# A change to a kernel

A Trainium2 kernel in raw Bass. Each change is traced through the code before it is run; then its result is given, and at the end why.

## The inputs

From the reference program:

~~~python
kernel_name = 'mk_gps_d1_gnn_r8_a1f707'
~~~

The reference program's inputs, by name, type and shape:

~~~text
x: float32 [1250, 512]
src: int32 [40000]
dst: int32 [40000]
edge_attr_20: float32 [40000, 20]
edge_attr_3: float32 [40000, 3]
edge_weight: float32 [40000]
L0_gnn_W_in2f_s: float32 [128, 128]
L0_gnn_W_in2f_v: float32 [128, 128]
L0_gnn_Wf1: float32 [20, 128]
L0_gnn_bf1: float32 [128]
L0_gnn_Wf2: float32 [128, 768]
L0_gnn_bf2: float32 [768]
L0_gnn_W1_s: float32 [256, 128]
L0_gnn_W1_v: float32 [256, 128]
L0_gnn_W2_s: float32 [128, 128]
L0_gnn_W2_v: float32 [128, 128]
L0_mix_Wq: float32 [512, 512]
L0_mix_bq: float32 [512]
L0_mix_Wk: float32 [512, 512]
L0_mix_bk: float32 [512]
L0_mix_Wv: float32 [512, 512]
L0_mix_bv: float32 [512]
L0_mix_Wo: float32 [512, 512]
L0_mix_bo: float32 [512]
L0_mix_gamma: float32 [512]
L0_mix_beta: float32 [512]
L0_ffn_router_w: float32 [8, 512]
L0_ffn_w_gate: float32 [8, 512, 1024]
L0_ffn_w_up: float32 [8, 512, 1024]
L0_ffn_w_down: float32 [8, 1024, 512]
~~~

## The kernel

This version passes the check below. Parts that the changes do not touch are left out, as marked.

~~~python
from contextlib import ExitStack
import concourse.bass as bass
from concourse import mybir
import numpy as np
F32 = mybir.dt.float32
BF16 = mybir.dt.bfloat16
I32 = mybir.dt.int32
U32 = mybir.dt.uint32
ALU = mybir.AluOpType
ACT = mybir.ActivationFunctionType
AX = mybir.AxisListType
P = 128
N, D = 1250, 512
NC_, CR = 10, 125
DJ = D // P
E = 40000
EP, EC = 125, 320
assert EP * EC == E
EF = E // P
# ... lines 20 to 28 left out
NG = -(-N // P)
# ... lines 30 to 55 left out
EX, HID = 8, 1024
# ... lines 57 to 69 left out
C_ID, C_TRI, C_IOTA = 0, P, 2 * P
# ... lines 71 to 74 left out
NKEEP = C_RANK + P
# ... lines 76 to 85 left out
def constants():
    c = np.zeros((P, NCONST), np.float32)
    c[:, C_ID:C_ID + P] = np.eye(P)
    c[:, C_TRI:C_TRI + P] = np.triu(np.ones((P, P)), 1)
# ... lines 90 to 117 left out
        self.eng, self.sem, self.n = eng, sem, 0
# ... lines 119 to 125 left out
def gps_layer(nc, t, out):
    ctx = ExitStack()
    with ctx:
        def sb(name, shape, dt=F32):
            return ctx.enter_context(nc.sbuf_tensor(name, shape, dt))
        def sem(name):
            return ctx.enter_context(nc.semaphore(name))
        table = nc.dram_tensor("node_table", (N, D), F32, kind="Internal").ap()
        edge_list = nc.dram_tensor("edge_list", (NT * P, RECW), F32, kind="Internal").ap()
        z_rows = nc.dram_tensor("z_rows", (N + P, D), F32, kind="Internal").ap()
        slot_list = nc.dram_tensor("slot_list", ((NBLK + 1) * BLK, 2), F32, kind="Internal").ap()
        acc = nc.dram_tensor("out_sums", (N + P, D), F32, kind="Internal").ap()
        psum = ctx.enter_context(nc.psum_tensor("psum", [P, 8 * 512], F32))
        bank = [psum[:, i * 512:(i + 1) * 512] for i in range(8)]
        const = sb("const", [P, NKEEP])
        ident = const[:, C_ID:C_ID + P]
        xrow = sb("xrow", [P, NC_, D])
# ... lines 143 to 156 left out
        bias = sb("bias", [P, D])
        wf2 = sb("wf2", [P, D])
        w_in = sb("w_in", [P, 2, P])
        w1 = sb("w1", [P, 4, P])
        w2 = sb("w2", [P, 2, P])
        routw = sb("routw", [P, DJ, EX])
        rout_v = sb("rout_v", [P, 3, EX])
        rout_s2, rout_v2 = sb("rout_s2", [P, EX]), sb("rout_v2", [P, 2, 3, EX])
        x_log = sb("x_log", [P, NC_, EX])
        passed, front_over, edges_over, w_scaled = sem("passed"), sem("front_over"), sem("edges_over"), sem("node_weights")
# ... lines 167 to 182 left out
        blocks = ctx.enter_context(ExitStack())
        block = blocks.enter_context(nc.Block())
        with ExitStack() as inner:
            def sbi(name, shape, dt=F32):
                return inner.enter_context(nc.sbuf_tensor(name, shape, dt))
# ... lines 188 to 226 left out
            ks = sbi("ks", [P, 2, D])
            x_space = sbi("x_space", [P, DJ * N + NC_ * D])
            xT = x_space[:, 0:DJ * N].rearrange("p (m n) -> p m n", m=DJ)
            xn = x_space[:, DJ * N:].rearrange("p (c d) -> p c d", c=NC_)
            wq, wk, wv, wo = (sbi(n, [P, DJ, D]) for n in ("wq", "wk", "wv", "wo"))
            rows = sbi("rows", [P, 5, D])
# ... lines 233 to 237 left out
            ke = spare[:, DJ * N:DJ * N + 2 * D].rearrange("p (a d) -> p a d", a=2)
            kt_ = sbi("kt_", [P, 2, D])
# ... lines 240 to 301 left out
            if True:
                @block.sync
                def _(sp):
                    flat = lambda n: t[n].rearrange("p t -> (p t)")
                    main = lambda n: flat(n)[0:P * EF].rearrange("(p t) -> p t", t=EF)
                    last = lambda n: flat(n)[P * EF:E].rearrange("(p t) -> p t", t=1)
# ... lines 308 to 310 left out
                    sp.dma_start(to_i[:ELAST, EF:EK], last("src")).then_inc(load_s, 16)
                    sp.dma_start(sconst[:], t["consts"][:, NKEEP:]).then_inc(load_c, 16)
                    sp.dma_start(const[:], t["consts"][:, 0:NKEEP]).then_inc(load_c, 16)
# ... lines 314 to 326 left out
                    sp.dma_start(from_i[:ELAST, EF:EK], last("dst")).then_inc(load_e, 16)
                    for c in range(NC_):
                        sp.dma_start(xrow[:CR, c, :], t["x"][c * CR:(c + 1) * CR, :]).then_inc(load_x, 16)
# ... lines 330 to 332 left out
                    for u in range(NQ):
# ... lines 334 to 338 left out
                        if u == KEYS_IN:
# ... lines 340 to 342 left out
                            for i, n in enumerate(("bk", "bv", "bo", "gamma", "beta")):
                                sp.dma_start(rows[:, i, :], t[n].to_broadcast([P, D])).then_inc(load_m, 16)
                        if u == ZEROS_OUT:
                            sp.wait_ge(quad_mm, u)
                            sp.dma_start(z_rows[N:N + P, :], zeros[:, 0:D]).then_inc(zeros_out, 16)
                            sp.dma_start(acc[N:N + P, :], zeros[:, 0:D]).then_inc(zeros_out, 16)
                            sp.wait_ge(dump_made, 1)
                            sp.dma_start(slot_list.rearrange("(p b) o -> p (b o)", p=P), dump[:].rearrange("p b o -> p (b o)")).then_inc(zeros_out, 16)
                        if u == QUERIES_IN:
# ... lines 352 to 355 left out
                            sp.dma_start(bias[:], t["bf2"].to_broadcast([P, D])).then_inc(load_w, 16)
                            sp.dma_start(wf2[:], t["wf2"]).then_inc(load_w, 16)
                            sp.dma_start(w1[:, 0:2, :], t["w1s"]).then_inc(load_w, 16)
                            sp.dma_start(w1[:, 2:4, :], t["w1v"]).then_inc(load_w, 16)
                            sp.dma_start(w2[:, 0, :], t["L0_gnn_W2_s"]).then_inc(load_w, 16)
                            sp.dma_start(w2[:, 1, :], t["L0_gnn_W2_v"]).then_inc(load_w, 16)
# ... lines 362 to 408 left out
                def _(pe):
# ... lines 410 to 432 left out
                    def turn_x(c):
# ... lines 434 to 438 left out
                        for j in range(DJ):
                            src = xn[:CR, c, 0:P] if j == 0 else xn[:CR, c, P + j - 1:D:3]
                            ins = nc.tensor.transpose(bank[c % 2][:, j * CR:(j + 1) * CR], src, const[:CR, C_ID:C_ID + CR])
# ... lines 442 to 471 left out
                    def kv_sums(c):
                        pe.wait_ge(v_rows, c + 1)
                        pe.wait_ge(ks_rows, c + 1)
                        for g in range(DJ):
                            ins = nc.tensor.matmul(bank[4 + g // 2][:, (g % 2) * 256:(g % 2) * 256 + P + 1], ks[:CR, c % 2, g * P:(g + 1) * P],
                                                   vs[:CR, c % 2, g, 0:P + 1], start=(c == 0 and g % 2 == 0), stop=(c == NC_ - 1),
                                                   skip_group_check=True)
# ... lines 479 to 502 left out
                    def turn_o(c):
# ... lines 504 to 508 left out
                        for j in range(DJ):
                            ins = nc.tensor.transpose(bank[2][:, j * CR:(j + 1) * CR], ao[:CR, c % 2, j * P:(j + 1) * P],
                                                      const[:CR, C_ID:C_ID + CR])
# ... lines 512 to 520 left out
                    def fold(n_):
                        pe.wait_ge(w_scaled, n_ + 1)
                        if n_ == 0:
                            for k, w in enumerate((w1[:, 2, :], w1[:, 3, :], w2[:, 0, :])):
                                nc.tensor.transpose(bank[4][:, k * P:(k + 1) * P], w, ident)
                            for j in range(DJ):
                                ins = nc.tensor.matmul(bank[5][:, 0:EX], const[:, C_ONE:C_ONE + P], routw[:, j, :], start=(j == 0), stop=(j == DJ - 1))
                        elif n_ == 1:
                            for a in range(2):
                                nc.tensor.matmul(bank[4][:, a * P:(a + 1) * P], w1T[:, a * P:(a + 1) * P], w2[:, 1, :], start=True, stop=True)
                            nc.tensor.matmul(bank[5][:, 0:2 * P], w2[:, 1, :], w1T, start=True, stop=True)
# ... lines 532 to 537 left out
                    def turn_final(c):
                        pe.wait_ge(x_final, c + 1)
                        pe.wait_ge(o_turned, min(c + 2, NC_))
                        for j in range(DJ):
                            ins = nc.tensor.transpose(bank[2][:, j * CR:(j + 1) * CR], xrow[:CR, c, j * P:(j + 1) * P], const[:CR, C_ID:C_ID + CR])
                        ins.then_inc(x_turned, 1)
                    def final_logits(c):
                        pe.wait_ge(x_cols, c + 1)
                        pe.wait_ge(o_norm, min(c + 3, NC_))
                        for j in range(DJ):
                            ins = nc.tensor.matmul(bank[0][:CR, 132 + c * EX:132 + (c + 1) * EX], xc[:, c % 2, j, :], routw[:, j, :],
                                                   start=(j == 0), stop=(j == DJ - 1), skip_group_check=True)
# ... lines 550 to 559 left out
                    nc.tensor.matmul(bank[MM][:, 328:328 + 3 * NB], const[:P // 2, C_ONE:C_ONE + P], diag[:].rearrange("p a b -> p (a b)"),
# ... lines 561 to 566 left out
                    for u in range(NQ):
# ... lines 568 to 573 left out
                        if u == SORT_AT + 1:
                            pe.wait_ge(ranked, 1)
                            nc.tensor.matmul(bank[MM][:, 0:3 * NB], const[:P // 2, C_ONE:C_ONE + P], sorted_[:].rearrange("p a b -> p (a b)"),
# ... lines 577 to 622 left out
                def _(act):
# ... lines 624 to 698 left out
                    nc.scalar.copy(tri_b[:], const[:, C_TRI:C_TRI + P])
# ... lines 700 to 737 left out
                def _(dve):
                    link = dve_chain.on(dve)
                    def weights_a(g):
# ... lines 741 to 747 left out
                        nc.vector.tensor_reduce(rn[:, g % 2, 0:n_], rsq[:, 0:n_], AX.X, ALU.add).then_inc(sq_done, 1)
# ... lines 749 to 758 left out
                    def equal(u):
                        iota = const[:, C_IOTA:C_IOTA + W].unsqueeze(1)
# ... lines 761 to 790 left out
                    def ranks():
                        h_ = P // 2
                        iota = const[:h_, C_IOTA:C_IOTA + NB]
                        own = const[:h_, C_TILE:C_TILE + 1]
# ... lines 795 to 797 left out
                        link(nc.vector.tensor_reduce(rank[:], beats[:], AX.X, ALU.add))
# ... lines 799 to 802 left out
                    def tables_a():
# ... lines 804 to 807 left out
                        link(nc.vector.tensor_reduce(ns[:], ng, AX.X, ALU.max))
# ... lines 809 to 816 left out
                        for j in range(SCOLS):
                            s = const[:, C_TILE + j:C_TILE + j + 1].to_broadcast([P, NG])
# ... lines 819 to 822 left out
                        link(nc.vector.tensor_reduce(tb[:, TS, :], past[:], AX.X, ALU.add))
                    def tables_b():
                        for j in range(SCOLS):
                            pick = inside[:, j, :].unsqueeze(1).to_broadcast([P, TS, NG])
                            link(nc.vector.tensor_tensor(spread[:], tile0[:].rearrange("p g j -> p j g"), pick, ALU.mult))
                            link(nc.vector.tensor_reduce(t_lo[:, j, :], spread[:], AX.X, ALU.add))
                            link(nc.vector.tensor_tensor(spread[:], tile1[:].rearrange("p g j -> p j g"), pick, ALU.mult))
                            link(nc.vector.tensor_reduce(t_hi[:, j, :], spread[:], AX.X, ALU.add))
                        s = const[:, C_TILE:C_TILE + SCOLS].unsqueeze(2).to_broadcast([P, SCOLS, TS])
# ... lines 832 to 837 left out
                    def constants_in(c):
                        dve.wait_ge(table_mm, NC_)
                        nc.vector.tensor_tensor(xn[:CR, c, :], xn[:CR, c, :], rows[:CR, 2, :], ALU.add).then_inc(added_in, 1)
                        nc.vector.tensor_tensor(xrow[:CR, c, :], xrow[:CR, c, :], rows[:CR, 4, :], ALU.add).then_inc(added_in, 1)
# ... lines 842 to 896 left out
                    def mixed(c):
# ... lines 898 to 901 left out
                        nc.vector.tensor_tensor(xrow[:CR, c, :], xrow[:CR, c, :], yy, ALU.add).then_inc(x_final, 1)
                    def keep_folded(n_):
                        dve.wait_ge(once_mm, TABLES + 1 + n_)
                        if n_ == 0:
                            nc.vector.tensor_copy(kt_[:, 0, 0:3 * P], bank[4][:, 0:3 * P])
                            for w, m in ((routw, DJ), (rout_v, 3)):
                                ins = nc.vector.scalar_tensor_tensor(w[:], bank[5][:, 0:EX].unsqueeze(1).to_broadcast([P, m, EX]), -1.0 / D, w[:], ALU.mult, ALU.add)
                        elif n_ == 1:
                            nc.vector.tensor_copy(w1[:, 2:4, :], bank[4][:, 0:2 * P].rearrange("p (a d) -> p a d", a=2))
                            nc.vector.tensor_copy(w12T, bank[5][:, 0:2 * P])
                            ins = nc.vector.tensor_copy(rout_s2[:], bank[5][:, 2 * P:2 * P + EX])
                        else:
                            ins = nc.vector.tensor_copy(rout_v2[:], bank[4][:, 0:6 * EX].rearrange("p (a i e) -> p a i e", a=2, i=3))
                        ins.then_inc(w_scaled, 1)
# ... lines 916 to 944 left out
                    for k, v in enumerate((nt, off, end)):
                        ins = nc.vector.tensor_scalar(diag[:, k, :], const[:P // 2, C_ID:C_ID + NB], v[:P // 2, 0:1], None, ALU.mult)
# ... lines 947 to 953 left out
                    link(nc.vector.tensor_reduce(tail[:], picked[:], AX.X, ALU.add))
# ... lines 955 to 962 left out
                    for u in range(1, NQ + 1):
# ... lines 964 to 981 left out
                        if u in STAT_AT:
                            if u == min(STAT_AT):
                                dve.wait_ge(load_x, 16 * NC_)
                            for c in STAT_AT[u]:
                                ins = nc.vector.bn_stats(stats[:CR, c, :], xrow[:CR, c, :])
# ... lines 987 to 994 left out
                        if u in NORM_AT:
                            dve.wait_ge(root_done, 1)
                            dve.wait_ge(zeroed, 16 * ZI)
                            for c in NORM_AT[u]:
                                nc.vector.tensor_scalar(xn[:CR, c, :], xrow[:CR, c, :], mv[:CR, c, 0:1], rstd[:CR, c:c + 1],
# ... lines 1000 to 1020 left out
                        if u == KV_END:
# ... lines 1022 to 1024 left out
                            nc.vector.tensor_scalar(w1[:, 0, :], w1[:, 0, :], Y0 * a, None, ALU.mult)
                            nc.vector.tensor_scalar(w1[:, 1, :], w1[:, 1, :], a / float(np.sqrt(3.0)), None, ALU.mult)
                            nc.vector.tensor_scalar(w1[:, 2, :], w1[:, 2, :], a, None, ALU.mult)
                            nc.vector.tensor_scalar(w1[:, 3, :], w1[:, 3, :], Y0 * a, None, ALU.mult)
                            nc.vector.tensor_scalar(w2[:], w2[:], b, None, ALU.mult).then_inc(w_scaled, 1)
# ... lines 1030 to 1040 left out
                            at_v.update(offsets(dve, OFFS_AT[u]))
                        if u - 1 in FOLD_AT:
                            keep_folded(FOLD_AT[u - 1])
                    dve.wait_ge(x_turned, 2 * NC_)
                    nc.vector.tensor_copy(x_log[:CR].rearrange("p c e -> p (c e)"), bank[0][:CR, 132:132 + NC_ * EX]).then_inc(front_over, 1)
        w_ctx = ctx.enter_context(ExitStack())
        halves = [w_ctx.enter_context(nc.sbuf_tensor(n_, [P, max(3 * DJ * HID, NG * 8 * P)], F32)) for n_ in ("shared0", "shared")]
        shared0, shared = halves
# ... lines 1049 to 1054 stand in the diff
        with ExitStack() as agg_ctx:
            agg = shared[:, 0:NG * 8 * P].rearrange("p (g c) -> p g c", g=NG)
            with ExitStack() as edge_ctx:
                def sbe(name, shape, dt=F32):
                    return edge_ctx.enter_context(nc.sbuf_tensor(name, shape, dt))
                NU = NS // TS
                G = 8
                LEAD = 3
                er = shared0[:, 0:NS * RECW].rearrange("p (u j r) -> p u j r", u=NU, j=TS)
                hT = sbe("hT", [P, 2, TS * P])
                gat = shared0[:, NS * RECW:NS * RECW + G * D].rearrange("p (g d) -> p g d", g=G)
# ... lines 1066 to 1074 left out
                if True:
                    @block.sync
                    def _(sp):
# ... lines 1078 to 1080 left out
                            return read_row(sp, scratch[0:1, :].bitcast(I32)[:, bass.ds(st * TS, TS)], 0, NT - 1)
                        def load(u, st, read):
                            tiles = numbers(st)
                            if read is not None:
                                wait_alone(sp, summed, read)
                            fetch(u, tiles)
                        def fetch(u, tiles):
                            for j in range(TS):
# ... lines 1089 to 1094 stand in the diff
                        for u in range(NU - 1):
                            fetch(u, ahead[u])
# ... lines 1097 to 1102 stand in the diff
                        def gather(k):
                            ix = er[:, k // TS, k % TS, RDST:RDST + 1].bitcast(U32)
                            nc.gpsimd.indirect_dma_start(out=gat[:, k % G, :], out_offset=None, in_=table,
                                                         in_offset=bass.IndirectOffsetOnAxis(ap=ix, axis=0)).then_inc(gathered[k % G], 16)
                        for k in range(G - 1):
                            if k % TS == 0:
                                pool.wait_ge(rec_in[k // TS], 16 * TS)
                            gather(k)
# ... lines 1111 to 1117 left out
                        with pool.Fori(0, n) as it:
# ... lines 1119 to 1121 left out
                    def _(act):
# ... lines 1123 to 1143 left out
                        def super_tiles(it, nu, last):
                            groups = read_row(act, st_group[:].rearrange("p i u -> p (i u)")[:, bass.ds(it * 8, nu)], 0, NG - 1)
                            for u in range(nu):
                                for j in range(TS):
                                    k = u * TS + j + LEAD
                                    if not last or k + TS < NE:
                                        seed(k, it * NS + (k + TS))
                                    if j == 1 and (not last or u + 2 < ENDS):
                                        copy_hidden(u, it * NU + (u + 2))
                                store_sums(it * NU + u, groups[u])
                        with act.Fori(0, n) as it:
# ... lines 1155 to 1157 left out
                    def _(dve):
                        n = n_passes(dve)
                        def messages(k, q, st, landed):
# ... lines 1161 to 1166 left out
                            nc.vector.tensor_tensor(m[:, 1:7, :].rearrange("p (a i) f -> p a i f", a=2),
                                                    g[:, P:D].rearrange("p (i f) -> p i f", i=3).unsqueeze(1).to_broadcast([P, 2, 3, P]),
# ... lines 1169 to 1178 left out
                        with dve.Fori(0, n) as it:
# ... lines 1180 to 1182 left out
                    def _(pe):
# ... lines 1184 to 1189 left out
                        def filters(k):
                            nc.tensor.matmul(WP[k % TS][:], hT[:, (k // TS) % 2, (k % TS) * P:(k % TS + 1) * P], wf2[:],
                                             start=False, stop=True, skip_group_check=True).then_inc(w_mm, 1)
                        def sums(u, st):
                            pe.wait_ge(made, st * (2 * TS) + 2 * TS)
                            pe.wait_ge(sums_read, st + 1)
                            for j in range(TS):
                                nc.tensor.matmul(SUMS[j * W:(j + 1) * W, 0:4 * P], er[:, u, j, RO:RO + W],
                                                 msg[:, (u % 2) * TS + j, 0:4, :].rearrange("p c f -> p (c f)"),
                                                 start=False, stop=True, skip_group_check=True)
                            for v in range(1, 4):
                                for j in range(TS):
                                    ins = nc.tensor.matmul(SUMS[j * W:(j + 1) * W, 4 * P:8 * P].rearrange("w (c f) -> w c f", f=P)[:, 0:v + 1:v, :],
                                                           er[:, u, j, RO + v * W:RO + (v + 1) * W],
                                                           msg[:, (u % 2) * TS + j, 3 + v:8:4 - v, :],
                                                           start=False, stop=(v == 3), skip_group_check=True)
# ... lines 1206 to 1222 left out
                        def super_tiles(it, nu, last):
                            for u in range(nu):
# ... lines 1225 to 1227 left out
                                if not last or u + 1 < nu:
# ... lines 1229 to 1232 left out
                                if not last or u + 2 < nu:
                                    turn_hidden((u + 2) % NU, st + 2, it * (16 * TS) + 16 * TS * (1 + (u + 2) // NU))
                                sums(u, st)
                        with pe.Fori(0, n) as it:
                            super_tiles(it, NU, False)
                        super_tiles(n, ENDS, True)
            aggT = agg_ctx.enter_context(nc.sbuf_tensor("aggT", [P, 8, NG * P], F32))
            agg_turned, placed_a, placed_b, placed_c, parted = (sem(n_) for n_ in (
                "sums_turned", "sums_placed_a", "sums_placed_b", "sums_placed_c", "groups_parted"))
            if True:
                def place_sums(copy, at, i, g, half_, done):
                    src = bank[i % 4 * 2 + half_][:].rearrange("p (c j w) -> p c w j", c=4, j=TS)
                    for j in range(TS):
                        ins = copy(aggT[:].rearrange("p c (w b) -> p c w b", b=NB)[:, half_ * 4:half_ * 4 + 4, :, bass.ds(at[g, j], 1)], src[:, :, :, j:j + 1])
# ... lines 1247 to 1293 left out
            with ExitStack() as node_ctx:
                def sbn(name, shape, dt=F32):
                    return node_ctx.enter_context(nc.sbuf_tensor(name, shape, dt))
                sT = sbn("sT", [P, N])
                z = sbn("z", [P, ZB - 2, D])
                z_at = [z[:, i, :] for i in range(ZB - 2)] + [bias[:], wf2[:]]
                s_r, s_l = scratch[:, 0:500], scratch[:, 500:1000]
                RT = [P, NC_, EX]
                lg2, t1, t2, mtot, pos, pos_2 = (scratch[:, 1000 + i * NC_ * EX:1000 + (i + 1) * NC_ * EX].rearrange("p (c e) -> p c e", c=NC_)
# ... lines 1303 to 1308 stand in the diff
                cnt_f, off_e = sbn("cnt_f", [P, EX]), sbn("off_e", [P, EX])
                start_f = sbn("start_f", [P, 2 * EX + 1])
                share = sbn("share", [P, EX + 1])
                runs = sbn("runs", [P, EX, 2])
                low, high = sbn("low", [P, EX]), sbn("high", [P, EX])
                tok = sbn("tok", [P, NC_], I32)
# ... lines 1315 to 1321 stand in the diff
                tok_in, acc_in = sem("tokens_loaded"), sem("residual_out")
                nvar, nroot = sem("node_var"), sem("node_root")
                REACH = [(n0 + nn) // CR for n0, nn in COLS]
                AT = 2
                if True:
                    @block.sync
                    def _(sp):
                        sp.dma_start(tok[:CR, :], t["token_cols"]).then_inc(tok_in, 16)
# ... lines 1330 to 1332 left out
                        for c in range(NC_):
                            sp.wait_ge(z_done, c + 1)
                            sp.dma_start(z_rows[c * CR:(c + 1) * CR, :], z_at[c % ZB][:CR, :]).then_inc(z_out[c % ZB], 16)
                        for u in range(ZB):
                            sp.wait_ge(z_out[u], 16 * len(range(u, NC_, ZB)))
                    @block.tensor
                    def _(pe):
                        def layer(k):
                            n0, nn = COLS[k]
                            nc.tensor.matmul(bank[k][:, 0:nn], w1[:, 0, :], aggT[:, 0, n0:n0 + nn], start=True, stop=False)
                            nc.tensor.matmul(bank[k][:, 0:nn], w1[:, 1, :], aggT[:, 4, n0:n0 + nn], start=False, stop=True).then_inc(n_mm, 1)
# ... lines 1344 to 1363 stand in the diff
                            rows_of(c)
                        pe.wait_ge(m_done, 1)
                        by_e = mtot[:CR].rearrange("p c e -> p e c")
                        nc.tensor.matmul(bank[5][:, 0:NC_ * EX], const[:CR, C_ONE:C_ONE + P], by_e, start=True, stop=True).then_inc(p_mm2, 1)
                        nc.tensor.matmul(bank[7][:CR, 0:NC_ * EX], const[:CR, C_TRI:C_TRI + CR], by_e, start=True, stop=True).then_inc(p_mm2, 1)
                    @block.scalar
                    def _(act):
                        nc.scalar.preload_act_table_set("natural_log_exp_and_others")
                        act.wait_ge(edges_over, 1)
                        def layer(k):
                            n0, nn = COLS[k]
                            act.wait_ge(n_mm, k + 1)
                            if k:
                                act.wait_ge(s_done, k)
                            l = s_l[:, 0:nn]
                            nc.scalar.activation(s_r[:, 0:nn], bank[k][:, 0:nn], ACT.Relu)
# ... lines 1380 to 1393 left out
                        def normalise(c):
# ... lines 1395 to 1397 left out
                            nc.scalar.activation(z_at[c % ZB][:CR, :], xrow[:CR, c, :], ACT.Identity, scale=rstd[:CR, c:c + 1],
                                                 bias=mneg[:CR, c:c + 1]).then_inc(z_done, 1)
# ... lines 1400 to 1409 left out
                    def _(dve):
                        link = dve_chain.on(dve)
                        nc.vector.memset(zero80[:], 0.0)
                        nc.vector.memset(before[:, 0:1], 0.0)
                        nc.vector.memset(start_f[:, 0:1], 0.0)
                        nc.vector.memset(share[:, 0:1], 0.0)
                        dve.wait_ge(tok_in, 16)
                        nc.vector.tensor_scalar(tok_2[:CR, :, 0], tok[:CR, :], 0xFFE0, None, ALU.bitwise_and)
                        link(nc.vector.tensor_scalar(tok_2[:CR, :, 1], tok[:CR, :], 0x1F, None, ALU.bitwise_and))
                        nc.vector.tensor_copy(tok_b[:CR], tok_2[:CR])
                        for k in range(2):
                            nc.vector.tensor_copy(pair[:CR, k, :, 0].bitcast(I32), tok[:CR, :])
                        def soft(k):
                            n0, nn = COLS[k]
# ... lines 1424 to 1445 stand in the diff
                            link(nc.vector.tensor_reduce(m[:CR, :], lg_, AX.X, ALU.max))
                            link(nc.vector.tensor_tensor(t1[:CR], lg_, m[:CR, :].unsqueeze(2).to_broadcast(R_), ALU.is_equal))
                            link(nc.vector.tensor_tensor(t2[:CR], t1[:CR], rev, ALU.mult))
# ... lines 1449 to 1459 stand in the diff
                        dve.wait_ge(p_mm2, 1)
                        link(nc.vector.tensor_tensor_scan(before[:, 1:], bank[5][:, 0:NC_ * EX], zero80[:], 0.0, ALU.add, ALU.max))
                        link(nc.vector.tensor_tensor(cnt_f[:], before[:, NC_:NC_ * EX + 1:NC_], before[:, 0:NC_ * EX:NC_], ALU.subtract))
                        link(nc.vector.tensor_scalar(cnt_i[:], cnt_f[:], 1.0, float(HALF - 1), ALU.max, ALU.add))
                        link(nc.vector.tensor_scalar(cnt_i[:], cnt_i[:], HALF.bit_length() - 1, None, ALU.arith_shift_right))
                        link(nc.vector.tensor_copy(cnt_f[:], cnt_i[:]))
                        link(nc.vector.tensor_tensor_scan(low[:], cnt_f[:], zero80[:, 0:EX], 0.0, ALU.add, ALU.max))
                        link(nc.vector.tensor_copy(cnt_i[:], low[:]))
# ... lines 1468 to 1472 left out
                        link(nc.vector.tensor_tensor(cnt_f[:], cnt_f[:], share[:, 1:], ALU.subtract))
                        link(nc.vector.tensor_scalar(runs[:, :, 0], cnt_f[:], 0.5, 1.0, ALU.mult, ALU.max))
                        link(nc.vector.tensor_tensor_scan(start_f[:, 1:], runs[:].rearrange("p e k -> p (e k)"), zero80[:, 0:2 * EX], 0.0, ALU.add, ALU.max))
                        nc.vector.tensor_copy(starts[:], start_f[0:1, :]).then_inc(routed, 1)
                        nc.vector.tensor_scalar(low[:], share[:, 0:EX], 1.0, None, ALU.subtract)
                        link(nc.vector.scalar_tensor_tensor(high[:], runs[:, :, 0], 2.0, share[:, 0:EX], ALU.mult, ALU.add))
                        nc.vector.tensor_scalar(high[:], high[:], 1.0, None, ALU.add)
                        nc.vector.scalar_tensor_tensor(off_e[:], share[:, 0:EX], -0.5, start_f[:, 0:2 * EX:2], ALU.mult, ALU.add)
                        dve.wait_ge(p_mm2, 2)
                        by_c = lambda a: a.rearrange("p (e c) -> p c e", c=NC_)
                        link(nc.vector.tensor_tensor(pos[:CR], by_c(bank[7][:CR, 0:NC_ * EX]), by_c(before[:CR, 0:NC_ * EX]), ALU.add))
                        each = lambda a: a.unsqueeze(1).to_broadcast(R_)
                        link(nc.vector.tensor_tensor(pos[:CR], pos[:CR], each(before[:CR, 0:NC_ * EX:NC_]), ALU.subtract))
                        nc.vector.scalar_tensor_tensor(pos_2[:CR], each(off_e[:CR, :]), float(BLK), pos[:CR], ALU.mult, ALU.add)
                        nc.vector.scalar_tensor_tensor(t1[:CR], pos[:CR], 1.0 / HALF, each(low[:CR, :]), ALU.mult, ALU.is_lt)
                        link(nc.vector.scalar_tensor_tensor(t2[:CR], pos[:CR], 1.0 / HALF, each(high[:CR, :]), ALU.mult, ALU.is_ge))
                        link(nc.vector.tensor_tensor(t2[:CR], t2[:CR], t1[:CR], ALU.subtract))
                        link(nc.vector.scalar_tensor_tensor(pos[:CR], t2[:CR], float(HALF), pos_2[:CR], ALU.mult, ALU.add))
                        link(nc.vector.tensor_tensor(prod[:CR], oh[:CR], pos[:CR].unsqueeze(1).to_broadcast([CR, 2, NC_, EX]), ALU.mult))
                        link(nc.vector.tensor_reduce(slot_f[:CR], prod[:CR], AX.X, ALU.add))
                        nc.vector.tensor_copy(slots[:CR], slot_f[:CR])
# ... lines 1494 to 1497 left out
        with ExitStack() as inner:
            def sbi(name, shape, dt=F32):
                return inner.enter_context(nc.sbuf_tensor(name, shape, dt))
# ... lines 1501 to 1506 left out
            zb = sbi("zb", [P, D])
            zT = sbi("zT", [P, DJ, BLK])
            zN = sbi("zN", [P, DJ, BLK])
            sg = sbi("sg", [P, 2, D])
            hid = sbi("hid", [P, 2, D])
            hidT = sbi("hidT", [P, HM, BLK])
            yo = sbi("yo", [P, D])
            yraw = sbi("yraw", [P, D])
            sums_in, last_to = sbi("sums_in", [P, D]), sbi("last_to", [P, 2])
# ... lines 1516 to 1523 left out
            if True:
# ... lines 1525 to 1530 left out
                def _(sp):
                    sp.wait_ge(z_in, 32)
                    sp.wait_ge(x2_done, NC_)
                    for c in range(NC_):
                        sp.dma_start(acc[c * CR:(c + 1) * CR, :], xrow[:CR, c, :]).then_inc(acc_in, 16)
                    sp.wait_ge(acc_in, 16 * NC_)
                    sp.wait_ge(routed, STARTS)
                    with sp.Fori(0, EX // 2 - 1) as e2:
# ... lines 1539 to 1548 left out
                def _(pool):
                    nb = n_blocks(pool)
# ... lines 1551 to 1565 left out
                    enter(0, 2)
                    for u in range(ZB):
                        pool.wait_ge(z_out[u], 16 * len(range(u, NC_, ZB)))
                    pool.wait_ge(ids_found, 1)
                    gather(first_ids[:, 0:1])
                    enter(2, 6)
                    pool.wait_ge(ids_found, 2)
                    pool.wait_ge(turned, 2)
                    gather(first_ids[:, 1:2])
                    enter(6, 2 * NC_)
                    pool.wait_ge(y_out, LISTED)
                    pool.wait_ge(acc_in, 16 * NC_)
                    with pool.Fori(2, nb + 1) as b:
                        wait_alone(pool, turned, b + 1)
                        pool.dma_start(ids[:], slot_list[bass.ds(b * BLK, BLK), :]).then_inc(ids_in, 16)
                        wait_alone(pool, y_out, b * 16 + (LISTED - 32))
                        pool.dma_start(to[:], slot_list[bass.ds(b * BLK - 2 * BLK, BLK), :]).then_inc(to_in, 16)
                        wait_alone(pool, ids_in, b * 16 - 16)
                        gather(ids[:, 0:1])
                        wait_alone(pool, to_in, b * 16 - 16)
                        give(b)
                    pool.dma_start(last_to[:], slot_list[bass.ds(nb * BLK - BLK, BLK), :]).then_inc(to_in, 16)
                    wait_alone(pool, to_in, nb * 16)
                    wait_alone(pool, y_out, nb * 16 + (LISTED - 16))
                    nc.gpsimd.indirect_dma_start(out=sums_in[:], out_offset=None, in_=acc,
                                                 in_offset=bass.IndirectOffsetOnAxis(ap=last_to[:, 0:1].bitcast(U32), axis=0)).then_inc(last_in, 16)
                    wait_alone(pool, gated, nb + 1)
                    pool.wait_ge(stored, 16)
                    nc.gpsimd.indirect_dma_start(out=out, out_offset=bass.IndirectOffsetOnAxis(ap=last_to[:, 0:1].bitcast(U32), axis=0),
                                                 in_=yo[:], in_offset=None, bounds_check=N - 1, oob_is_err=False).then_inc(last_out, 16)
                    pool.wait_ge(last_out, 16)
                @block.tensor
                def _(pe):
# ... lines 1599 to 1609 left out
                    def run_blocks(first, end, parts):
                        with pe.Fori(first, end) as b:
                            def hidden(dest, w, h_):
                                for j in range(DJ):
                                    for lo, hi, u in parts:
                                        ins = nc.tensor.matmul(dest[lo:hi, :], zT[:, j, lo:hi], w[u][:, j, h_ * D:(h_ + 1) * D],
                                                               start=(j == 0), stop=(j == DJ - 1), skip_group_check=True)
# ... lines 1617 to 1622 left out
                            def down(m):
                                for lo, hi, u in parts:
                                    ins = nc.tensor.matmul(Y[lo:hi, :], hidT[:, m, lo:hi], wdown[u][:, m, :],
                                                           start=(m == 0), stop=(m == HM - 1), skip_group_check=True)
# ... lines 1627 to 1651 left out
                    with pe.Fori(0, EX // 2 - 1) as e2:
# ... lines 1653 to 1663 left out
                def _(act):
                    nb = n_blocks(act)
                    act.wait_ge(z_done, NC_)
# ... lines 1667 to 1676 left out
                    with act.Fori(1, nb) as b:
# ... lines 1678 to 1682 left out
                def _(dve):
                    nb = n_blocks(dve)
# ... lines 1685 to 1694 left out
                    def picks(n_):
                        for h_ in range(2):
                            c0, c1 = h_ * NC_ // 2, (h_ + 1) * NC_ // 2
                            R_ = [CR, c1 - c0, P]
                            nc.vector.tensor_tensor(pick[:CR, n_, c0:c1, :], const[:CR, C_RANK:C_RANK + P].unsqueeze(1).to_broadcast(R_),
# ... lines 1700 to 1711 left out
                        nc.vector.tensor_copy(first_ids[:, n_:n_ + 1], bank[5 + n_][:, 0:1]).then_inc(ids_found, 1)
                    read_ids(0)
                    picks(1)
                    read_ids(1)
                    dve.wait_ge(turned, 2)
                    nc.vector.tensor_copy(zT[:], Y[:].rearrange("p (j n) -> p j n", j=DJ)).then_inc(zt_done, 1)
                    def gate(b):
                        dve.wait_ge(y_bank, b + 2)
                        dve.wait_ge(y_out, b * 16 + LISTED)
                        dve.wait_ge(to_in, b * 16 + 16)
                        nc.vector.tensor_scalar(yo[:], yraw[:], to[:, 1:2], None, ALU.mult).then_inc(gated, 1)
                    def block_(b, last):
                        if last is not None:
                            gate(last)
                        dve.wait_ge(zt_done, b + 1)
                        for h_ in range(2):
                            dve.wait_ge(silu_done, b * 2 + (h_ + 1))
                            dve.wait_ge(gu_mm, b * 4 + (2 * h_ + 2))
                            ins = nc.vector.tensor_tensor(hid[:, h_, :], sg[:, h_, :], UP[h_][:], ALU.mult)
                            if h_ == 0:
                                ins.then_inc(hid_first, 1)
                                dve.wait_ge(hid_first, b + 1)
                                for i in range(BLK // W):
                                    for q in range(P // W):
                                        ins = nc.vector.transpose(hidT[q * W:(q + 1) * W, 0:DJ, i * W:(i + 1) * W],
                                                                  hid[i * W:(i + 1) * W, 0, :].rearrange("t (j p) -> t j p", j=DJ)[:, :, q * W:(q + 1) * W])
                                ins.then_inc(first_turned, 1)
                            else:
                                ins.then_inc(hid_done, 1)
                        turn(b * 16 + 32)
                        copy_turned(b + 3)
                    block_(0, None)
                    with dve.Fori(1, nb) as b:
                        block_(b, b - 1)
                    dve.wait_ge(last_in, 16)
                    dve.wait_ge(y_mm, nb)
                    nc.vector.scalar_tensor_tensor(yo[:], bank[4][:], last_to[:, 1:2], sums_in[:], ALU.mult, ALU.add).then_inc(gated, 1)
        blocks.close()
def _by_component(w):
    return np.ascontiguousarray(np.stack([w[:P]] + [w[P + i::3] for i in range(3)], axis=1))
def kernel(**inputs):
    import concourse.bacc as bacc
    from concourse.bass_utils import run_bass_kernel_spmd
# ... lines 1755 to 1758 left out
    four = lambda w: np.ascontiguousarray(np.stack([w[:, 0, :, 0], w[:, 1, :, 0], w[:, 1, :, 1], w[:, 0, :, 1]], axis=1).reshape(w.shape[0], D))
    host = {
# ... lines 1761 to 1768 left out
        "wo": np.ascontiguousarray(a["L0_mix_Wo"].reshape(DJ, P, D).transpose(1, 0, 2)),
        "bq": np.ascontiguousarray(a["L0_mix_bq"].reshape(DJ, P).T),
    }
    for n in ("bk", "bv", "bo", "gamma", "beta"):
        host[n] = a["L0_mix_" + n].reshape(1, D)
# ... lines 1774 to 1782 left out
    out = nc.dram_tensor("out_x", (N, D), F32, kind="ExternalOutput").ap()
# ... lines 1784 to 1786 left out
~~~

## The check

Each version is built for the chip and then run in the instruction-level simulator with its race detector on. The run must end, and the outputs must be finite and agree with the reference within bounds. A version can fail by a data race, a semaphore race, a deadlock, NaN or inf, wrong values, a read of memory that it has not written, or a refusal by the build. The simulator fills memory that was never written with NaN and refuses most reads of bytes that still belong to an earlier tile. The race detector takes semaphore waits and drains, with what follows from them, as order. Queue order serves between TensorE's matmuls and transposes, except in the row-tile case below; on another engine it does not order a compute instruction's write after an earlier compute instruction's read, whatever the distance. It also counts as data races, when nothing orders them, two engines on one PSUM bank and 32-partition quadrant, reads included; two matmuls from different row tiles of one tiling mode into one bank and quadrant; and two Pool instructions in which different Q7 cores both read or both write the same 16 partitions, the cores being counted from each operand's start partition. A wait on an engine's compute instruction covers its earlier compute instructions. Most reads of SBUF or PSUM bytes last written under another tensor's name are refused, padding included.

## Change 1, to the kernel above

~~~diff
--- before.py
+++ after.py
@@ -1049,6 +1049,8 @@
         wgate, wup, wdown = ([h_[:, i_ * DJ * HID:(i_ + 1) * DJ * HID].rearrange("p (j h) -> p j h", j=nj) for h_ in halves]
                              for i_, nj in enumerate((DJ, DJ, HM)))
         w_in_s = [sem(f"expert_loaded{u}") for u in range(2)]
+        joined = w_ctx.enter_context(nc.sbuf_tensor("joined", [P, 2, 3, P + EX], F32))
+        joined_s = sem("weights_joined")
         w_views = [(wgate, t["L0_ffn_w_gate"].rearrange("e (j p) h -> p (e j) h", p=P), DJ),
                    (wup, t["L0_ffn_w_up"].rearrange("e (j p) h -> p (e j) h", p=P), DJ),
                    (wdown, t["L0_ffn_w_down"].rearrange("e (m p) d -> p (e m) d", p=P), HM)]
@@ -1089,6 +1091,7 @@
                                 sp.dma_start(er[:, u, j, :], edge_list[bass.ds(tiles[j] * P, P), :]).then_inc(rec_in[u], 16)
                         ahead = [numbers(u) for u in range(NU - 1)]
                         sp.wait_ge(front_over, 1)
+                        sp.wait_ge(w_scaled, 4)
                         sp.wait_ge(zeroed, 16 * ZI)
                         for i in range(3):
                             sp.wait_ge(placed[i], 16 * sum(min(QC, EK - u * QC) for u in range(i, NQ, 3)))
@@ -1097,6 +1100,9 @@
                         with sp.Fori(0, n) as it:
                             for u in range(NU):
                                 load((u + NU - 1) % NU, it * NU + (u + NU - 1), it * NU + (u + 2))
+                        for i in range(3):
+                            sp.dma_start(joined[:, :, i, 0:P], w1[:, 2:4, :]).then_inc(joined_s, 16)
+                            sp.dma_start(joined[:, :, i, P:], rout_v2[:, :, i, :]).then_inc(joined_s, 16)
                     @block.gpsimd
                     def _(pool):
                         n = n_passes(pool)
@@ -1303,6 +1309,7 @@
                                           for i in range(6))
                 oh, prod = sbn("oh", [P, 2, NC_, EX]), sbn("prod", [P, 2, NC_, EX])
                 m1, m2, mx, dd, mneg = (sbn(n_, [P, NC_]) for n_ in ("m1", "m2", "mx", "dd", "mneg"))
+                v_log = sbn("v_log", [P, NC_, EX])
                 zero80 = sbn("zero80", [P, NC_ * EX])
                 before = sbn("before", [P, NC_ * EX + 1])
                 cnt_i = sbn("cnt_i", [P, EX], I32)
@@ -1315,7 +1322,7 @@
                 tok_2 = sbn("tok_2", [P, NC_, 2], I32)
                 n_mm, n_copied, s_soft, s_done = (sem(n_) for n_ in (
                     "node_mm", "node_soft_steps", "node_soft", "node_s_done"))
-                g_mm, x2_done, z_done, l_mm = (sem(n_) for n_ in ("gnn_mm", "x2_done", "z_done", "logits_mm"))
+                g_mm, x2_done, z_done = (sem(n_) for n_ in ("gnn_mm", "x2_done", "z_done"))
                 z_out, d_done, e_done, m_done, p_mm2 = (sem(n_) for n_ in (
                     "z_out", "gap_done", "gap_exp", "choices", "prefix_mm"))
                 z_out = [z_out] + [sem(f"z_out{i}") for i in range(1, ZB)]
@@ -1344,20 +1351,20 @@
                         def rows_of(c):
                             k = next(i for i, r in enumerate(REACH) if c < r)
                             cols = slice(c * CR, (c + 1) * CR)
-                            out_, log_ = bank[3 + c % 3][:CR, :], bank[6][:CR, c * EX:(c + 1) * EX]
+                            v_, s_ = bank[3 + c % 3][:CR, :], bank[6 + c % 2][:CR, 0:P]
                             if c >= 3:
                                 pe.wait_ge(x2_done, c - 2)
                             for i in range(3):
                                 for a, ch in enumerate((5 + i, 1 + i)):
-                                    nc.tensor.matmul(out_[:, P + i:D:3], aggT[:, ch, cols], w1[:, 2 + a, :], start=(a == 0), stop=(a == 1), skip_group_check=True)
-                                    nc.tensor.matmul(log_, aggT[:, ch, cols], rout_v2[:, a, i, :], start=(i == 0 and a == 0), stop=False, skip_group_check=True)
+                                    nc.tensor.matmul(v_[:, i * (P + EX):(i + 1) * (P + EX)], aggT[:, ch, cols], joined[:, a, i, :],
+                                                     start=(a == 0), stop=(a == 1 and i > 0), skip_group_check=True)
                             pe.wait_ge(s_done, k + 1)
-                            nc.tensor.matmul(out_[:, 0:P], sT[:, cols], w2[:, 0, :], start=True, stop=True, skip_group_check=True).then_inc(g_mm, 1)
-                            nc.tensor.matmul(log_, sT[:, cols], rout_s2[:], start=False, stop=True, skip_group_check=True).then_inc(l_mm, 1)
+                            nc.tensor.matmul(v_[:, P:P + EX], sT[:, cols], rout_s2[:], start=False, stop=True, skip_group_check=True)
+                            nc.tensor.matmul(s_, sT[:, cols], w2[:, 0, :], start=True, stop=True, skip_group_check=True).then_inc(g_mm, 1)
                         pe.wait_ge(placed_a, NG)
                         pe.wait_ge(placed_b, NG - len(BY_ACT))
                         pe.wait_ge(placed_c, len(BY_ACT))
-                        pe.wait_ge(w_scaled, 4)
+                        pe.wait_ge(joined_s, 16 * 6)
                         for k in range(len(COLS)):
                             layer(k)
                         for c in range(NC_):
@@ -1424,22 +1431,31 @@
                             dve.wait_ge(s_soft, k + 1)
                             nc.vector.scalar_tensor_tensor(sT[:, n0:n0 + nn], s_r[:, 0:nn], LOG2, s_l[:, 0:nn],
                                                            ALU.subtract, ALU.add).then_inc(s_done, 1)
+                        def parts(c):
+                            return bank[3 + c % 3][:CR, 0:3 * (P + EX)].rearrange("p (i d) -> p i d", i=3)
+                        def logits(c):
+                            dve.wait_ge(g_mm, c + 1)
+                            nc.vector.tensor_reduce(v_log[:CR, c, :], parts(c)[:, :, P:].rearrange("p i e -> p e i"), AX.X, ALU.add)
                         def residual(c):
-                            dve.wait_ge(g_mm, c + 1)
-                            nc.vector.tensor_tensor(xrow[:CR, c, :], xrow[:CR, c, :], bank[3 + c % 3][:CR, :], ALU.add).then_inc(x2_done, 1)
+                            nc.vector.tensor_tensor(xrow[:CR, c, 0:P], xrow[:CR, c, 0:P], bank[6 + c % 2][:CR, 0:P], ALU.add)
+                            of_v = xrow[:CR, c, P:].rearrange("p (d i) -> p d i", i=3)
+                            nc.vector.tensor_tensor(of_v, of_v, parts(c)[:, :, 0:P].rearrange("p i d -> p d i"), ALU.add).then_inc(x2_done, 1)
                             dve.wait_ge(x2_done, c + 1)
                             link(nc.vector.bn_stats(stats[:CR, c, :], xrow[:CR, c, :]))
                             link(nc.vector.bn_aggr(mv[:CR, c, :], stats[:CR, c, :]))
                             nc.vector.tensor_scalar(mneg[:CR, c:c + 1], mv[:CR, c, 0:1], -1.0, None, ALU.mult)
                             nc.vector.tensor_scalar(rstd[:CR, c:c + 1], mv[:CR, c, 1:2], EPS, None, ALU.add).then_inc(nvar, 1)
                         soft(0)
+                        logits(0)
                         residual(0)
                         soft(1)
-                        for c in range(1, NC_):
+                        for c in range(1, NC_ - 1):
+                            logits(c)
                             residual(c)
                             if c == AT + 1:
                                 soft(2)
-                        dve.wait_ge(l_mm, NC_)
+                        dve.wait_ge(g_mm, NC_)
+                        link(nc.vector.tensor_reduce(v_log[:CR, NC_ - 1, :], parts(NC_ - 1)[:, :, P:].rearrange("p i e -> p e i"), AX.X, ALU.add))
                         R_ = [CR, NC_, EX]
                         rev = const[:CR, C_REV:C_REV + EX].unsqueeze(1).to_broadcast(R_)
                         def first_max(lg_, m, k):
@@ -1449,11 +1465,12 @@
                             link(nc.vector.tensor_reduce(mx[:CR, :], t2[:CR], AX.X, ALU.max))
                             link(nc.vector.tensor_tensor(oh[:CR, k], t2[:CR], mx[:CR, :].unsqueeze(2).to_broadcast(R_), ALU.is_equal))
                         lg = prod[:CR, 0]
-                        link(nc.vector.tensor_tensor(lg, bank[6][:CR, 0:NC_ * EX].rearrange("p (c e) -> p c e", c=NC_), x_log[:CR], ALU.add))
+                        link(nc.vector.tensor_tensor(lg, v_log[:CR], x_log[:CR], ALU.add))
                         first_max(lg, m1, 0)
                         link(nc.vector.scalar_tensor_tensor(lg2[:CR], oh[:CR, 0], -BIG, lg, ALU.mult, ALU.add))
                         first_max(lg2[:CR], m2, 1)
                         nc.vector.tensor_tensor(mtot[:CR], oh[:CR, 0], oh[:CR, 1], ALU.add).then_inc(m_done, 1)
+                        residual(NC_ - 1)
                         link(nc.vector.tensor_tensor(dd[:CR], m2[:CR], m1[:CR], ALU.subtract))
                         dve.wait_ge(nroot, 3 * NC_)
                         nc.vector.tensor_tensor(dd[:CR], dd[:CR], rstd[:CR, :], ALU.mult).then_inc(d_done, 1)
~~~

### Trace

1. The hunks, in order.
   - Hunk 1: allocates `joined` [128, 2, 3, 136] F32 in `w_ctx` (3264 bytes per partition) and the semaphore `joined_s`.
   - Hunk 2: the sync engine also waits for `w_scaled` at 4.
   - Hunk 3: after its edge loop, the sync engine issues six DMAs that fill `joined` from `w1[:, 2:4, :]` and `rout_v2`.
   - Hunk 4: allocates `v_log` [128, 10, 8], 320 bytes.
   - Hunk 5: drops the semaphore `l_mm`.
   - Hunk 6: `rows_of` puts the vector parts and logits in `bank[3 + c % 3]` (408 columns) and the scalar part in `bank[6 + c % 2]`. The tensor engine waits for `joined_s` at 96 in place of `w_scaled` at 4.
   - Hunk 7: adds `parts` and `logits`, splits `residual` into two adds, and takes `residual(9)` out of the loop.
   - Hunk 8: the logit sum reads `v_log`, and `residual(9)` runs after the `m_done` increment.

2. Does `joined` have its bytes before its first read? The counts are two DMAs for each of three `i`, six times 16, which is 96, and the tensor engine has `pe.wait_ge(joined_s, 16 * 6)`. Each `i` writes columns 0:128 and 128:136 for both `a`, so all 2 x 3 x 136 elements are written under the name `joined`. The shapes agree: [128, 2, 128] with `w1[:, 2:4, :]`, and [128, 2, 8] with `rout_v2[:, :, i, :]`. The full count means that all data has landed, as the Trainium skill's DMA page states. Closed by that wait.

3. Are the sources final when copied? `w_scaled` gets one increment at `KV_END` and one from each of `keep_folded(0)`, `(1)` and `(2)`, making 4. `sp.wait_ge(w_scaled, 4)` stands before the DMAs. The removed tensor wait also covered `w1[:, 0:2]`, `w2` and `rout_s2`. The order now runs from the vector engine to the sync engine, through the DMAs, to `joined_s`, so those reads stay ordered. No cycle shows: the four increments come from the front phase, before `front_over`.

4. Matmul operands. `aggT[:, ch, cols]` is 128 by 125, `joined[:, a, i, :]` is 128 by 136, and the output is 125 by 136. The three outputs cover columns 0:136, 136:272 and 272:408, inside one bank of 512. These are legal. The vector adds take one PSUM tensor and one SBUF tensor, and the reduction reads PSUM with a stride and writes SBUF, also legal. The growth of under 4 KiB has no total that can be formed from the printed lines.

5. Do the accumulation flags hold? For one `c` the issue order in `v_` is: i=0 start then add; i=1 start then add; i=2 start then add; then `v_[:, P:P + EX]` with `start=False`. Those last columns, 128:136, are the logit columns of i=0. The Trainium skill's PSUM page says that a `first_mm` clears the written bits of the whole 2 KiB bank on the quadrants that the output touches, leaving the data. The start for i=1 therefore clears the bits at 128:136, and the matmuls for i=1 and i=2 set bits only in 136:408. The scalar logit matmul finds its bits clear and overwrites. The i=0 vector part of every logit is lost, giving finite but wrong routing logits. The 128-column message parts survive, since each pair is finished before the next start. This is a value fault on every row tile.

6. Are banks 3 to 5 safe to reuse? Tile c reuses the bank of c-3. `pe.wait_ge(x2_done, c - 2)` covers residuals 0 to c-3, and `logits(c-3)` runs before that residual on the same engine. For c=3 the value is 1, for c=9 it is 7, covering residual 6. This period of three matches the wait.

7. Are banks 6 and 7 safe? `s_` has period two, so tile c reuses the bank last read by `residual(c-2)`, which would need `x2_done` at c-1. The wait gives only c-2.
   - c=5: `s_` is bank 7, last read by `residual(3)`. The wait is `x2_done` at 3, covering residuals 0, 1 and 2.
   - c=9: `s_` is bank 7, read by `residual(7)`. The wait is 7, covering 0 to 6.
   
   Could `pe.wait_ge(s_done, k + 1)` supply the order? `soft(2)` is the last increment, and it is issued after `residual(3)` at `c == AT + 1`, so for c=9 it covers at most residual 3. The read of bank 7 in `residual(7)` and the matmul for tile 9 are left with no order. They touch the same columns 0:128 on partitions 0 to 124. This is a data race and also a bank conflict.

8. The end of the section. `mtot` increments `m_done`, and then `residual(NC_ - 1)` reads `bank[6 + 9 % 2]`, bank 7, columns 0:128. The tensor engine waits for `m_done` at 1, runs the bank 5 matmul and then writes `bank[7][:CR, 0:NC_ * EX]`, columns 0:80. The increment precedes the residual read, so it does not cover it. The vector wait for `p_mm2` comes after the read and cannot hold the matmul back. This is a second unordered pair on bank 7. The bank 5 prefix is safe here: its last reader was tile 8, before `m_done`, while tile 9 uses bank 3.

9. The remaining vector changes. `logits(c)` waits for `g_mm` at c+1, and that increment is on the last matmul of the tile, which covers the logit matmul before it. For tile 9 the reduction follows `g_mm` at 10 and is linked. Earlier `v_log` slices are followed by residuals that wait on their own later `x2_done`, so they are complete. `mneg` and `rstd` for tile 9 are written before `nvar`, and `nroot` at 30 is waited for only after `residual(9)`, so the delayed residual causes no deadlock.

10. Weighing. The lost logit part of step 5 is certain, but appears as a wrong value only when outputs are compared. The bank 7 pairs of steps 7 and 8 lack any ordering wait on every schedule, and a race detector meets them while the kernel runs, ahead of the comparison. The forecast is a data race in PSUM, first between a tile's scalar matmul and the residual two tiles back.

Verdict before the run: it fails with a data race (chance of passing: 2 in 100).

### Result

The version failed with a data race.

~~~text
PsumBankConflict: PSUM bank conflict (core 0): PE WRITE(psum) and the earlier DVE READ(psum) both use PSUM bank 6, partitions 0-31, and nothing orders them: the earlier instruction is DVE instruction #1617 and engine PE is only synchronized with DVE instructions through #1615.
Prior Instruction I-9452 : DVE TensorTensor out=[dt.float32@xrow_set:[[5120, 125], [1, 128]]] in=[dt.float32@xrow_set:[[5120, 125], [1, 128]], dt.float32@psum_set+3072:[[4096, 125], [1, 128]]] op=AluOpType.add 
Current Instruction I-9247 :  PE Matmult out=[dt.float32@psum_set+3072:[[4096, 125], [1, 128]]] in=[dt.float32@w2_set:[[256, 128], [1, 128]], dt.float32@sT_set+250:[[1250, 128], [1, 125]]] start_tensor_calc=True stop_tensor_calc=True tile_size=(128, 128) tile_position=(0, 0)  update:S[gnn_mm]++1
~~~

## Trying a fix

Step 7 names this fault; the run meets it earlier, at tile 2 (`sT_set+250`), against `residual(0)` on bank 6, because `if c >= 3` skips the wait. Tile c needs `residual(c - 2)`, counted by `x2_done` at c - 1. Steps 5 and 8 are mended too.

~~~diff
--- before.py
+++ after.py
@@ -1353,10 +1353,10 @@
                             cols = slice(c * CR, (c + 1) * CR)
                             v_, s_ = bank[3 + c % 3][:CR, :], bank[6 + c % 2][:CR, 0:P]
-                            if c >= 3:
-                                pe.wait_ge(x2_done, c - 2)
+                            if c >= 2:
+                                pe.wait_ge(x2_done, c - 1)
                             for i in range(3):
                                 for a, ch in enumerate((5 + i, 1 + i)):
                                     nc.tensor.matmul(v_[:, i * (P + EX):(i + 1) * (P + EX)], aggT[:, ch, cols], joined[:, a, i, :],
-                                                     start=(a == 0), stop=(a == 1 and i > 0), skip_group_check=True)
+                                                     start=(i == 0 and a == 0), stop=(a == 1 and i > 0), skip_group_check=True)
                             pe.wait_ge(s_done, k + 1)
                             nc.tensor.matmul(v_[:, P:P + EX], sT[:, cols], rout_s2[:], start=False, stop=True, skip_group_check=True)
@@ -1373,5 +1373,5 @@
                         by_e = mtot[:CR].rearrange("p c e -> p e c")
                         nc.tensor.matmul(bank[5][:, 0:NC_ * EX], const[:CR, C_ONE:C_ONE + P], by_e, start=True, stop=True).then_inc(p_mm2, 1)
-                        nc.tensor.matmul(bank[7][:CR, 0:NC_ * EX], const[:CR, C_TRI:C_TRI + CR], by_e, start=True, stop=True).then_inc(p_mm2, 1)
+                        nc.tensor.matmul(bank[6][:CR, 0:NC_ * EX], const[:CR, C_TRI:C_TRI + CR], by_e, start=True, stop=True).then_inc(p_mm2, 1)
                     @block.scalar
                     def _(act):
@@ -1498,5 +1498,5 @@
                         dve.wait_ge(p_mm2, 2)
                         by_c = lambda a: a.rearrange("p (e c) -> p c e", c=NC_)
-                        link(nc.vector.tensor_tensor(pos[:CR], by_c(bank[7][:CR, 0:NC_ * EX]), by_c(before[:CR, 0:NC_ * EX]), ALU.add))
+                        link(nc.vector.tensor_tensor(pos[:CR], by_c(bank[6][:CR, 0:NC_ * EX]), by_c(before[:CR, 0:NC_ * EX]), ALU.add))
                         each = lambda a: a.unsqueeze(1).to_broadcast(R_)
                         link(nc.vector.tensor_tensor(pos[:CR], pos[:CR], each(before[:CR, 0:NC_ * EX:NC_]), ALU.subtract))
~~~

The count c - 1 covers `residual(c - 2)`, which needs only tile c - 2, so no cycle follows. One start per tile keeps the bits at columns 128:136, and the other parts overwrite where bits are clear. Bank 6 was last read by `residual(8)`, before `m_done`. The remaining risk is a left-out tensor line that relied on `m_done` for banks 3 or 7; later writes there likely wait for later vector work. Chance of passing: 86 in 100.

The patched version passed the check.

The run confirms that the patched version passes; it was not run on a chip. It tested the three hunks together, so the flag and bank 6 edits are not proven alone. The patch cures the fault. It also orders more than the fault needs: the vector products, which need `x2_done` at c - 2, now also wait for `residual(c - 2)`. The forecast's remark on later tensor lines guessed at left-out code.

## Why change 1 failed

The deciding rule is in the check and on the Trainium skill's PSUM page: a TensorE write and a VectorE read of one bank and quadrant need ordering. Before the change the scalar part shared the three-bank `out_`, which the old wait fitted. If the accesses meet in time on a chip, the page describes `PSUM_COLLISION` and wrong reads; if tile 2's write comes before the read, it overwrites tile 0's scalar product.

The trace in hindsight. The forecast was right. Step 7 decided it: a period of two against a wait for a period of three. It tried only tiles 5 and 9, both on bank 7, and missed the first pair. Step 10 therefore names "The bank 7 pairs", though its closing words, a scalar matmul against the residual two tiles back, fit the message.

The `residual(9)` conflict of step 8 and the lost logit part of step 5 follow from the code and the PSUM page, but no run showed either; the patched version has neither. Space rested on a total that the printed lines do not give, and the result shows that the build accepted the version.

To carry over. When an output is split over PSUM bank rings of different length, recompute the reuse wait for each ring and start with the first tile that reuses a bank, including tiles that a guard such as `c >= 3` skips. Also check any start flag issued later in a bank and quadrant that hold an unfinished sum.
